# Attention phase: three rotating PSUM banks for the row-maximum scores, with the shift transpose sharing that rotation

A Trainium2 kernel in raw Bass, reviewed for correctness before it was run.

## The reference

~~~python
import numpy as np
import jax
import jax.numpy as jnp
def _softmax(x, axis=-1):
    return jax.nn.softmax(x, axis=axis)
def _gelu(x):
    return jax.nn.gelu(x, approximate=True)
def _silu(x):
    return jax.nn.silu(x)
def _sigmoid(x):
    return jax.nn.sigmoid(x)
def _layernorm(x, axis=-1, eps=1e-05):
    m = jnp.mean(x, axis=axis, keepdims=True)
    v = jnp.var(x, axis=axis, keepdims=True)
    return (x - m) / jnp.sqrt(v + eps)
def _scatter_add(tgt, idx, src, axis=0):
    return tgt.at[idx].add(src)
def _segment_sum(src, seg, n):
    return jax.ops.segment_sum(src, seg, n)
kernel_name = 'mk_seq_preln_d2_jaxref_r4_a45f63'
def setup_inputs(seed: int=0):
    np.random.seed(seed)
    _w = jnp.asarray
    def _L0_attn_setup():
        import jax, jax.numpy as jnp
        import numpy as np
        DIM = 256
        HEADS = 16
        HEAD_DIM = DIM // HEADS
        B, N = (2, 512)
        SCALE = 1.0 / np.float32(np.sqrt(DIM))
        def _split_heads(t):
            b, n, _ = t.shape
            return jnp.moveaxis(t.reshape(b, n, HEADS, HEAD_DIM), 2, 0)
        key = jax.random.key(seed)
        ks = jax.random.split(key, 9)
        s = 0.02
        return {'x': jax.random.normal(ks[0], (B, N, DIM), dtype=jnp.float32), 'Wq': jax.random.normal(ks[1], (DIM, DIM), dtype=jnp.float32) * s, 'bq': jax.random.normal(ks[2], (DIM,), dtype=jnp.float32) * s, 'Wk': jax.random.normal(ks[3], (DIM, DIM), dtype=jnp.float32) * s, 'bk': jax.random.normal(ks[4], (DIM,), dtype=jnp.float32) * s, 'Wv': jax.random.normal(ks[5], (DIM, DIM), dtype=jnp.float32) * s, 'bv': jax.random.normal(ks[6], (DIM,), dtype=jnp.float32) * s, 'Wo': jax.random.normal(ks[7], (DIM, DIM), dtype=jnp.float32) * s, 'bo': jax.random.normal(ks[8], (DIM,), dtype=jnp.float32) * s}
    _L0_attn_in = _L0_attn_setup()
    def _L0_ffn_setup():
        import jax, jax.numpy as jnp
        import numpy as np
        D_MODEL = 256
        HIDDEN = 1024
        N_ROUTING = 2
        key = jax.random.key(seed)
        ks = jax.random.split(key, 10)
        s = 0.02
        x = jax.random.normal(ks[0], (4, 1024, D_MODEL), dtype=jnp.float32)
        gate_w = jax.random.normal(ks[1], (N_ROUTING, D_MODEL), dtype=jnp.float32) * s
        w1 = jax.random.normal(ks[2], (N_ROUTING, D_MODEL, HIDDEN), dtype=jnp.float32) * s
        b1 = jax.random.normal(ks[3], (N_ROUTING, HIDDEN), dtype=jnp.float32) * s
        w2 = jax.random.normal(ks[4], (N_ROUTING, HIDDEN, D_MODEL), dtype=jnp.float32) * s
        b2 = jax.random.normal(ks[5], (N_ROUTING, D_MODEL), dtype=jnp.float32) * s
        sw1 = jax.random.normal(ks[6], (D_MODEL, HIDDEN), dtype=jnp.float32) * s
        sb1 = jax.random.normal(ks[7], (HIDDEN,), dtype=jnp.float32) * s
        sw2 = jax.random.normal(ks[8], (HIDDEN, D_MODEL), dtype=jnp.float32) * s
        sb2 = jax.random.normal(ks[9], (D_MODEL,), dtype=jnp.float32) * s
        return {'x': x, 'gate_w': gate_w, 'w1': w1, 'b1': b1, 'w2': w2, 'b2': b2, 'sw1': sw1, 'sb1': sb1, 'sw2': sw2, 'sb2': sb2}
    _L0_ffn_in = _L0_ffn_setup()
    def _L1_attn_setup():
        import jax, jax.numpy as jnp
        import numpy as np
        B, N, H = (4, 1024, 256)
        NUM_HEADS = 16
        HEAD_DIM = H // NUM_HEADS
        EPS = 1e-05
        def _layernorm(x, g, b):
            mu = jnp.mean(x, axis=-1, keepdims=True)
            var = jnp.mean(jnp.square(x - mu), axis=-1, keepdims=True)
            return (x - mu) * jax.lax.rsqrt(var + EPS) * g + b
        key = jax.random.key(seed)
        ks = jax.random.split(key, 12)
        s = 0.02
        return {'x': jax.random.normal(ks[0], (B, N, H), dtype=jnp.float32), 'w_qkv': jax.random.normal(ks[1], (3 * H, H), dtype=jnp.float32) * s, 'b_qkv': jax.random.normal(ks[2], (3 * H,), dtype=jnp.float32) * s, 'w_g1': jax.random.normal(ks[3], (HEAD_DIM, H), dtype=jnp.float32) * s, 'b_g1': jax.random.normal(ks[4], (HEAD_DIM,), dtype=jnp.float32) * s, 'w_g2': jax.random.normal(ks[5], (H, HEAD_DIM), dtype=jnp.float32) * s, 'b_g2': jax.random.normal(ks[6], (H,), dtype=jnp.float32) * s, 'w_out': jax.random.normal(ks[7], (H, H), dtype=jnp.float32) * s, 'b_out': jax.random.normal(ks[8], (H,), dtype=jnp.float32) * s, 'ln_g': jnp.ones((H,), dtype=jnp.float32), 'ln_b': jnp.zeros((H,), dtype=jnp.float32)}
    _L1_attn_in = _L1_attn_setup()
    def _L1_ffn_setup():
        import jax, jax.numpy as jnp
        import numpy as np
        B, S, D = (4, 128, 256)
        E, K, H = (64, 8, 64)
        ES, HS = (2, 512)
        key = jax.random.key(seed)
        ks = jax.random.split(key, 8)
        scale = 0.02
        rn = lambda k, shape, s: jax.random.normal(k, shape, jnp.float32) * s
        return {'x': rn(ks[0], (B, S, D), 1.0), 'router_w': rn(ks[1], (D, E), scale), 'router_b': jnp.zeros((E,), jnp.float32), 'w1': rn(ks[2], (E, D, H), scale), 'b1': jnp.zeros((E, H), jnp.float32), 'w2': rn(ks[3], (E, H, D), scale), 'b2': jnp.zeros((E, D), jnp.float32), 'sw1': rn(ks[4], (ES, D, HS), scale), 'sb1': jnp.zeros((ES, HS), jnp.float32), 'sw2': rn(ks[5], (ES, HS, D), scale), 'sb2': jnp.zeros((ES, D), jnp.float32)}
    _L1_ffn_in = _L1_ffn_setup()
    _d = {'L0_attn_x': _L0_attn_in['x'], 'L0_attn_Wq': _L0_attn_in['Wq'], 'L0_attn_bq': _L0_attn_in['bq'], 'L0_attn_Wk': _L0_attn_in['Wk'], 'L0_attn_bk': _L0_attn_in['bk'], 'L0_attn_Wv': _L0_attn_in['Wv'], 'L0_attn_bv': _L0_attn_in['bv'], 'L0_attn_Wo': _L0_attn_in['Wo'], 'L0_attn_bo': _L0_attn_in['bo'], 'L0_ffn_gate_w': _L0_ffn_in['gate_w'], 'L0_ffn_w1': _L0_ffn_in['w1'], 'L0_ffn_b1': _L0_ffn_in['b1'], 'L0_ffn_w2': _L0_ffn_in['w2'], 'L0_ffn_b2': _L0_ffn_in['b2'], 'L0_ffn_sw1': _L0_ffn_in['sw1'], 'L0_ffn_sb1': _L0_ffn_in['sb1'], 'L0_ffn_sw2': _L0_ffn_in['sw2'], 'L0_ffn_sb2': _L0_ffn_in['sb2'], 'L1_attn_w_qkv': _L1_attn_in['w_qkv'], 'L1_attn_b_qkv': _L1_attn_in['b_qkv'], 'L1_attn_w_g1': _L1_attn_in['w_g1'], 'L1_attn_b_g1': _L1_attn_in['b_g1'], 'L1_attn_w_g2': _L1_attn_in['w_g2'], 'L1_attn_b_g2': _L1_attn_in['b_g2'], 'L1_attn_w_out': _L1_attn_in['w_out'], 'L1_attn_b_out': _L1_attn_in['b_out'], 'L1_attn_ln_g': _L1_attn_in['ln_g'], 'L1_attn_ln_b': _L1_attn_in['ln_b'], 'L1_ffn_router_w': _L1_ffn_in['router_w'], 'L1_ffn_router_b': _L1_ffn_in['router_b'], 'L1_ffn_w1': _L1_ffn_in['w1'], 'L1_ffn_b1': _L1_ffn_in['b1'], 'L1_ffn_w2': _L1_ffn_in['w2'], 'L1_ffn_b2': _L1_ffn_in['b2'], 'L1_ffn_sw1': _L1_ffn_in['sw1'], 'L1_ffn_sb1': _L1_ffn_in['sb1'], 'L1_ffn_sw2': _L1_ffn_in['sw2'], 'L1_ffn_sb2': _L1_ffn_in['sb2']}
    _x0 = _d['L0_attn_x']
    _d['L0_attn_x'] = jax.random.normal(jax.random.fold_in(jax.random.key(seed), 1), (1, 4096, 256), dtype=_x0.dtype)
    del _x0
    return _d
def reference(L0_attn_x, L0_attn_Wq, L0_attn_bq, L0_attn_Wk, L0_attn_bk, L0_attn_Wv, L0_attn_bv, L0_attn_Wo, L0_attn_bo, L0_ffn_gate_w, L0_ffn_w1, L0_ffn_b1, L0_ffn_w2, L0_ffn_b2, L0_ffn_sw1, L0_ffn_sb1, L0_ffn_sw2, L0_ffn_sb2, L1_attn_w_qkv, L1_attn_b_qkv, L1_attn_w_g1, L1_attn_b_g1, L1_attn_w_g2, L1_attn_b_g2, L1_attn_w_out, L1_attn_b_out, L1_attn_ln_g, L1_attn_ln_b, L1_ffn_router_w, L1_ffn_router_b, L1_ffn_w1, L1_ffn_b1, L1_ffn_w2, L1_ffn_b2, L1_ffn_sw1, L1_ffn_sb1, L1_ffn_sw2, L1_ffn_sb2):
    def _L0_attn_ref(x, Wq, bq, Wk, bk, Wv, bv, Wo, bo):
        import jax, jax.numpy as jnp
        import numpy as np
        DIM = 256
        HEADS = 16
        HEAD_DIM = DIM // HEADS
        B, N = (2, 512)
        SCALE = 1.0 / np.float32(np.sqrt(DIM))
        def _split_heads(t):
            b, n, _ = t.shape
            return jnp.moveaxis(t.reshape(b, n, HEADS, HEAD_DIM), 2, 0)
        q = _split_heads(x @ Wq.T + bq)
        k = _split_heads(x @ Wk.T + bk)
        v = _split_heads(x @ Wv.T + bv)
        scores = jnp.einsum('hbnd,hbmd->hbnm', k, q) * SCALE
        attn = jax.nn.softmax(scores, axis=-1)
        out = jnp.einsum('hbnm,hbmd->hbnd', attn, v)
        out = jnp.moveaxis(out, 0, 2).reshape(x.shape[0], x.shape[1], DIM)
        return out @ Wo.T + bo
    def _L0_ffn_ref(x, gate_w, w1, b1, w2, b2, sw1, sb1, sw2, sb2):
        import jax, jax.numpy as jnp
        import numpy as np
        D_MODEL = 256
        HIDDEN = 1024
        N_ROUTING = 2
        B, S, D = x.shape
        xf = x.reshape(-1, D)
        gate_scores = xf @ gate_w.T
        gate_probs = jax.nn.softmax(gate_scores, axis=-1)
        top1 = jnp.argmax(gate_probs, axis=-1)
        one_hot = jax.nn.one_hot(top1, N_ROUTING, dtype=xf.dtype)
        masked = xf[None, :, :] * one_hot.T[:, :, None]
        h = jax.nn.relu(jnp.einsum('end,edh->enh', masked, w1) + b1[:, None, :])
        expert_out = jnp.einsum('enh,ehd->end', h, w2) + b2[:, None, :]
        routing_output = expert_out.sum(axis=0)
        shared = jax.nn.relu(xf @ sw1 + sb1) @ sw2 + sb2
        return (routing_output + shared).reshape(B, S, D)
    def _L1_attn_ref(x, w_qkv, b_qkv, w_g1, b_g1, w_g2, b_g2, w_out, b_out, ln_g, ln_b):
        import jax, jax.numpy as jnp
        import numpy as np
        B, N, H = (4, 1024, 256)
        NUM_HEADS = 16
        HEAD_DIM = H // NUM_HEADS
        EPS = 1e-05
        def _layernorm(x, g, b):
            mu = jnp.mean(x, axis=-1, keepdims=True)
            var = jnp.mean(jnp.square(x - mu), axis=-1, keepdims=True)
            return (x - mu) * jax.lax.rsqrt(var + EPS) * g + b
        b, n, hdim = x.shape
        qkv = jnp.einsum('bnh,oh->bno', x, w_qkv) + b_qkv
        q, k, v = jnp.split(qkv, 3, axis=-1)
        def split_heads(t):
            return t.reshape(b, n, NUM_HEADS, HEAD_DIM).transpose(0, 2, 1, 3)
        q, k, v = (split_heads(q), split_heads(k), split_heads(v))
        q = jax.nn.silu(q)
        k = jax.nn.softmax(k, axis=-2)
        if n <= HEAD_DIM:
            attn = jnp.einsum('bhnd,bhmd->bhnm', q, k)
            out = jnp.einsum('bhnm,bhmd->bhnd', attn, v)
        else:
            kv = jnp.einsum('bhnd,bhne->bhde', k, v)
            out = jnp.einsum('bhnd,bhde->bhne', q, kv)
        out = out.transpose(0, 2, 1, 3).reshape(b, n, hdim)
        out = _layernorm(out, ln_g, ln_b)
        gate_hidden = jnp.einsum('bnh,dh->bnd', x, w_g1) + b_g1
        gate = jax.nn.sigmoid(jnp.einsum('bnd,hd->bnh', gate_hidden, w_g2) + b_g2)
        out = out * gate
        out = jnp.einsum('bnh,oh->bno', out, w_out) + b_out
        return out
    def _L1_ffn_ref(x, router_w, router_b, w1, b1, w2, b2, sw1, sb1, sw2, sb2):
        import jax, jax.numpy as jnp
        import numpy as np
        B, S, D = (4, 128, 256)
        E, K, H = (64, 8, 64)
        ES, HS = (2, 512)
        b_, s_, d_ = x.shape
        xf = x.reshape(-1, d_)
        probs = jax.nn.softmax(xf @ router_w + router_b, axis=-1)
        tw, ti = jax.lax.top_k(probs, K)
        tw = tw / jnp.sum(tw, axis=-1, keepdims=True)
        def body(acc, p):
            W1, B1, W2, B2, e = p
            h = jax.nn.silu(xf @ W1 + B1) @ W2 + B2
            cw = jnp.sum(jnp.where(ti == e, tw, 0.0), axis=-1)
            return (acc + cw[:, None] * h, None)
        routed, _ = jax.lax.scan(body, jnp.zeros_like(xf), (w1, b1, w2, b2, jnp.arange(w1.shape[0])))
        def shared_mlp(W1, B1, W2, B2):
            return jax.nn.silu(xf @ W1 + B1) @ W2 + B2
        shared = jnp.sum(jax.vmap(shared_mlp)(sw1, sb1, sw2, sb2), axis=0)
        return (routed + shared).reshape(b_, s_, d_)
    x = L0_attn_x
    x = x + _L0_attn_ref(_layernorm(x, axis=-1), L0_attn_Wq, L0_attn_bq, L0_attn_Wk, L0_attn_bk, L0_attn_Wv, L0_attn_bv, L0_attn_Wo, L0_attn_bo)
    x = x + _L0_ffn_ref(_layernorm(x, axis=-1), L0_ffn_gate_w, L0_ffn_w1, L0_ffn_b1, L0_ffn_w2, L0_ffn_b2, L0_ffn_sw1, L0_ffn_sb1, L0_ffn_sw2, L0_ffn_sb2)
    x = x + _L1_attn_ref(_layernorm(x, axis=-1), L1_attn_w_qkv, L1_attn_b_qkv, L1_attn_w_g1, L1_attn_b_g1, L1_attn_w_g2, L1_attn_b_g2, L1_attn_w_out, L1_attn_b_out, L1_attn_ln_g, L1_attn_ln_b)
    x = x + _L1_ffn_ref(_layernorm(x, axis=-1), L1_ffn_router_w, L1_ffn_router_b, L1_ffn_w1, L1_ffn_b1, L1_ffn_w2, L1_ffn_b2, L1_ffn_sw1, L1_ffn_sb1, L1_ffn_sw2, L1_ffn_sb2)
    return x
_drawn_inputs = setup_inputs
def setup_inputs(seed=0):
    import zlib
    import numpy as np
    out = dict(_drawn_inputs(seed))
    spreads = {'L1_attn_ln_g': (1.0, 0.6),
     'L1_attn_ln_b': (0.0, 0.542),
     'L1_ffn_router_b': (0.0, 0.353),
     'L1_ffn_b1': (0.0, 0.8),
     'L1_ffn_b2': (0.0, 0.719),
     'L1_ffn_sb1': (0.0, 0.8),
     'L1_ffn_sb2': (0.0, 0.1)}
    factors = {'L0_attn_Wq': 8.0,
     'L0_attn_bq': 64.0,
     'L0_attn_Wk': 8.0,
     'L0_attn_bk': 8.0,
     'L0_attn_Wv': 8.0,
     'L0_attn_bv': 4.067,
     'L0_attn_Wo': 5.192,
     'L0_ffn_b1': 12.35,
     'L0_ffn_sb1': 16.877,
     'L1_attn_w_g1': 8.0,
     'L1_attn_b_g1': 64.0,
     'L1_attn_w_g2': 8.0,
     'L1_attn_b_g2': 63.64,
     'L1_attn_b_out': 3.034,
     'L1_ffn_w1': 6.338,
     'L1_ffn_w2': 5.992,
     'L0_attn_bo': 5.725,
     'L0_ffn_b2': 4.42,
     'L0_ffn_sb2': 5.208}
    for name, (base, spread) in spreads.items():
        noise = np.random.default_rng([zlib.crc32(name.encode()), seed]).standard_normal(out[name].shape)
        drawn = base * np.exp(spread * noise) if base else spread * noise
        out[name] = jnp.asarray(drawn.astype(out[name].dtype))
    for name, factor in factors.items():
        out[name] = (out[name] * factor).astype(out[name].dtype)
    return out
~~~

## The kernel before

This version passed the check below.

Parts that the change does not touch are left out, as marked.

~~~python
from contextlib import ExitStack
import concourse.bass as bass
from concourse import mybir
F32 = mybir.dt.float32
F32R = mybir.dt.float32r
BF16 = mybir.dt.bfloat16
ALU = mybir.AluOpType
ACT = mybir.ActivationFunctionType
AX = mybir.AxisListType
P = 128
D = 256
KC = D // P
T = 4096
TB = 512
NB = T // TB
TT = TB // P
HEADS = 16
HD = D // HEADS
EPS = 1e-5
def ds(i, n):
    return bass.ds(i * n, n)
def alone(eng, passed):
    eng.sem_inc(passed, 1)
def feature_major(ap):
    return ap.rearrange("(k p) n -> p k n", p=P)
def column(ap):
    return ap.rearrange("(c p) -> p c", p=P)
def product3(nc, out, w, x, first, last):
    nc.tensor.matmul(out, w[0], x[0], start=first, stop=False)
    nc.tensor.matmul(out, w[0], x[1], start=False, stop=False)
    return nc.tensor.matmul(out, w[1], x[0], start=False, stop=last)
def project3(nc, out, w, x, cols, first=True, last=True):
    for k in range(KC):
        mm = product3(nc, out, [v[:, k, cols] for v in w], [v[:, k, :] for v in x],
                      first and k == 0, last and k == KC - 1)
    return mm
class PhaseSemaphores:
    def __init__(self, nc, phase):
        self.nc, self.phase, self.held, self.from_zero = nc, phase, [], []
    def __call__(self, name, from_zero=False):
        self.held.append(self.nc.alloc_semaphore(f"{self.phase}_{name}"))
        if from_zero:
            self.from_zero.append(len(self.held) - 1)
        return self.held[-1]
    def start(self):
        for n, s in enumerate(self.held):
            if n not in self.from_zero:
                self.nc.gpsimd.sem_inc(s, FIRST)
        self.nc.all_engine_barrier()
    def __enter__(self):
        return self
    def __exit__(self, *_):
        self.nc.clear_and_free_semaphores(self.held)
        self.nc.all_engine_barrier()
FIRST = 1
def count(events):
    return events + FIRST
class LayerNorm:
    def __init__(self, name, nc, sb, sem, ones, xT, x_ready, mean_ps, var_ps):
# ... lines 60 to 117 left out
NATURAL = [("L0_attn_Wq", 2), ("L0_attn_Wk", 2), ("L0_attn_Wv", 2), ("L0_attn_Wo", 2),
           ("L1_attn_w_qkv", 6), ("L1_attn_w_out", 2)]
CHUNKS = sum(n for _, n in NATURAL)
def chunk_of(name):
    at = 0
    for n, c in NATURAL:
        if n == name:
            return at * P
        at += c
def setup_phase(nc, d, K):
    with ExitStack() as ctx:
        sb = lambda n, s, t: ctx.enter_context(nc.sbuf_tensor(n, s, t))
# ... lines 130 to 133 left out
        ps = ctx.enter_context(nc.psum_tensor("setup_ps", [P, 4, TB], F32))
# ... lines 135 to 138 left out
        GROUPS = CHUNKS // 2
        LOADS = len(NATURAL) + 2
        with nc.Block() as block:
# ... lines 142 to 161 left out
            def _(pe):
                pe.wait_ge(consts, 3)
                pe.wait_ge(loaded, 16 * LOADS)
                for g in range(GROUPS):
                    if g >= 4:
                        pe.wait_ge(lo_done, g - 3)
                    for c in range(2):
                        for k in range(KC):
                            mm = nc.tensor.transpose(
                                ps[:, g % 4, k * D + c * P:k * D + (c + 1) * P],
                                natural[:, 2 * g + c, k * P:(k + 1) * P], ident[:, :])
                    mm.then_inc(turned, 1)
                pe.wait_ge(lo_done, GROUPS)
                for k in range(KC):
                    nc.tensor.transpose(ps[:, 0, k * HD:(k + 1) * HD], g1_nat[:, k * P:(k + 1) * P],
                                        ident[0:HD, 0:HD])
                for k in range(KC):
                    mm = nc.tensor.transpose(ps[0:HD, 1, k * P:(k + 1) * P], g2_nat[:, k, :],
                                             ident[:, :])
                mm.then_inc(turned, 1)
            @block.scalar
            def _(act):
                act.wait_ge(consts, 3)
                nc.scalar.copy(K["ident_b"][:, :], ident[:, :]).then_inc(ident_b, 1)
                for g in range(GROUPS):
                    act.wait_ge(turned, g + 1)
                    nc.scalar.copy(wt_hi[:, :, g * D:(g + 1) * D],
                                   ps[:, g % 4, :].rearrange("p (k n) -> p k n", k=KC)).then_inc(hi_done, 1)
                act.wait_ge(turned, GROUPS + 1)
                nc.scalar.copy(K["g1_hi"][:, :, :],
                               ps[:, 0, 0:KC * HD].rearrange("p (k n) -> p k n", k=KC)).then_inc(hi_done, 1)
                nc.scalar.copy(K["g2_hi"][:, :], ps[0:HD, 1, 0:D]).then_inc(hi_done, 1)
            @block.vector
            def _(dve):
                for g in range(GROUPS):
                    dve.wait_ge(hi_done, g + 1)
                    nc.vector.tensor_tensor(
                        wt_lo[:, :, g * D:(g + 1) * D], ps[:, g % 4, :].rearrange("p (k n) -> p k n", k=KC),
                        wt_hi[:, :, g * D:(g + 1) * D].bitcast(F32), ALU.subtract).then_inc(lo_done, 1)
                dve.wait_ge(hi_done, GROUPS + 2)
                nc.vector.tensor_tensor(
                    K["g1_lo"][:, :, :], ps[:, 0, 0:KC * HD].rearrange("p (k n) -> p k n", k=KC),
                    K["g1_hi"][:, :, :].bitcast(F32), ALU.subtract)
                nc.vector.tensor_tensor(K["g2_lo"][:, :], ps[0:HD, 1, 0:D],
                                        K["g2_hi"][:, :].bitcast(F32), ALU.subtract)
PARTS = 3
def qkv0_phase(nc, d, K, V_all):
    with ExitStack() as ctx:
        sb = lambda n, s, t: ctx.enter_context(nc.sbuf_tensor(n, s, t))
        sem = ctx.enter_context(PhaseSemaphores(nc, "qkv0"))
        ps = lambda n, s: ctx.enter_context(nc.psum_tensor(n, s, F32))
# ... lines 213 to 218 left out
        v_bias = sb("v_bias", [P, D], F32)
        turn_ps, ln_ps = ps("turn_ps", [P, KC, TB]), ps("ln_ps", [P, 2, TB])
        qk_ps, v_ps = ps("qk_ps", [P, 2, TB]), ps("v_ps", [P, 2, TB])
        passed = sem("passed")
        x_loaded, bias_loaded, turned, xT_ready = sem("x_loaded"), sem("bias_loaded"), sem("turned0"), sem("xT_ready")
# ... lines 224 to 227 left out
        WQK = [(K["wt_hi"], K["wt_lo"])]
# ... lines 229 to 232 left out
        with nc.Block() as block:
            @block.sync
            def _(sp):
# ... lines 236 to 238 left out
                with sp.Fori(0, NB) as i:
# ... lines 240 to 243 left out
                    for c in range(4):
                        sp.wait_ge(low_ready, count(i * 4 + c + 1))
                        alone(sp, passed)
                        dst = d["QS"] if c < 2 else d["KS"]
                        sp.dma_start(
                            dst.rearrange("j (k p) n -> p k j n", p=P)[:, c % 2, :, ds(i, TB)],
# ... lines 250 to 253 left out
            def _(pe):
                with pe.Fori(0, NB) as i:
# ... lines 256 to 264 left out
                    for c in range(4):
                        if c < 2:
                            pe.wait_ge(rest_ready, count(4 * i + c))
                        else:
                            pe.wait_ge(rest_ready, count(4 * i + c - 1))
                        if c == 0:
# ... lines 271 to 284 left out
            def _(act):
                act.wait_ge(bias_loaded, count(48))
                with act.Fori(0, NB) as i:
# ... lines 288 to 292 left out
                    for c in range(4):
                        act.wait_ge(qk_done, count(4 * i + c + 1))
                        if c < 2:
                            act.wait_ge(rest_ready, count(4 * i))
                            act.wait_ge(qk_stored, count(64 * i))
                        else:
                            act.wait_ge(rest_ready, count(4 * i + c - 1))
                        bias = qk_bias[:, c:c + 1]
# ... lines 301 to 307 left out
            def _(dve):
                dve.wait_ge(bias_loaded, count(48))
                with dve.Fori(0, NB) as i:
                    ln.vector(dve, i)
                    for c in range(4):
                        dve.wait_ge(high_ready, count(4 * i + c + 1))
                        nc.vector.tensor_tensor(rest[:, c % 2, :], full[:, c % 2, :], parts[:, c, 0, :],
                                                ALU.subtract).then_inc(rest_ready, 1)
                        dve.wait_ge(mid_ready, count(4 * i + c + 1))
                        nc.vector.tensor_tensor(parts[:, c, 2, :], rest[:, c % 2, :], parts[:, c, 1, :],
                                                ALU.subtract).then_inc(low_ready, 1)
                    for t in range(TT // 2):
                        dve.wait_ge(v_done, count(2 * i + t + 1))
                        nc.vector.tensor_tensor(
                            V_all[:, bass.ds(i * TT + 2 * t, 2), :],
                            v_ps[:, t, :].rearrange("p (a n) -> p a n", a=2),
                            v_bias[:, :].unsqueeze(1).to_broadcast([P, 2, D]), ALU.add).then_inc(v_ready, 1)
MC = T // P
QUADS = MC // 4
STACK = 6 * HD
ROWS = STACK + PARTS
K_PARTS = (0, 0, 0, 1, 1, 2)
Q_PARTS = (0, 1, 2, 0, 1, 0)
SCALE = 1.0 / D ** 0.5
def attention_phase(nc, d, K, V_all):
    with ExitStack() as ctx:
        sb = lambda n, s, t: ctx.enter_context(nc.sbuf_tensor(n, s, t))
        sem = ctx.enter_context(PhaseSemaphores(nc, "att"))
        ps = lambda n, s: ctx.enter_context(nc.psum_tensor(n, s, F32))
        QST = sb("QST", [P, 2, T], BF16)
        KA = sb("KA", [P, 2, TB], BF16)
        KB = sb("KB", [P, 2, TB], BF16)
        VH = sb("VH", [P, 2, MC, 2 * HD], F32)
        PR = sb("PR", [P, 4, 2, TB], F32)
        PM = sb("PM", [P, 2, TT, NB], F32)
        neg = sb("neg", [P, 2, TT], F32)
        neg_rest = sb("neg_rest", [P, TT], F32)
        NM = sb("NM", [P, TT, 4], BF16)
        OS = sb("OS", [P, 2, TB], F32)
        OG = sb("OG", [2 * HD, 3, TB], F32)
        O2 = sb("O2", [2 * HD, 3, TB], F32)
        SB = ps("SB", [P, 2, 2, TB])
        A = ps("A", [P, 2, TB])
        PV = ps("PV", [P, TB])
        TN = ps("TN", [P, TB])
        q_loaded = [sem(f"q_loaded{i}") for i in range(2)]
        ka_loaded = [sem(f"ka_loaded{i}") for i in range(2)]
        kb_loaded = [sem(f"kb_loaded{i}") for i in range(2)]
        passed = sem("passed")
        rows_set, ones_set, vh_ready = sem("rows_set"), sem("ones_set"), sem("vh_ready")
        b_done = sem("b_done")
        a_done = sem("a_done")
        b_free = sem("b_free")
        a_free = sem("a_free")
        p_free = sem("p_free")
        os_free = sem("os_free")
        AHEAD = 2
        neg_ready, neg_high, neg_left, neg_parts = (
            sem("neg_ready"), sem("neg_high"), sem("neg_left"), sem("neg_parts"))
        shift_turned, shift_ready = sem("shift_turned"), sem("shift_ready")
        pv_read, groups_moved, half_sums, o_stored = (
            sem("pv_read"), sem("groups_moved", from_zero=True), sem("half_sums"),
            sem("o_stored", from_zero=True))
        STEPS = HEADS * NB
        UNITS = TT * NB
        LOAD = 16 * len(K_PARTS)
        def in_steps(eng, body):
            with eng.Fori(0, HEADS // 2) as pair:
                for hp in range(2):
                    with eng.Fori(0, NB // 2 - 1) as two:
                        for par in range(2):
                            body(pair * NB + two + hp * (NB // 2), pair, hp, None, par)
                    for nb in (NB - 2, NB - 1):
                        body(pair * NB + (hp * NB + nb) // 2, pair, hp, nb, nb % 2)
        sem.start()
        with nc.Block() as block:
            @block.sync
            def _(sp):
# ... lines 386 to 389 left out
                def load_k(dst, par, head, nb, signal):
                    load_stack(dst[:, par, :], "KS", K_PARTS, head, slice(nb * TB, (nb + 1) * TB),
                               signal[par])
                def head_loads(h, hp, following):
                    for nb in range(NB):
                        t = h * NB + nb
                        sp.wait_ge(b_done, count(t * (2 * QUADS)))
                        load_k(KB, (nb + 1) % 2, h if nb + 1 < NB else following, (nb + 1) % NB, kb_loaded)
                        sp.wait_ge(a_done, count((t + 1) * UNITS))
                        load_k(KA, nb % 2, h if nb + 2 < NB else following, (nb + 2) % NB, ka_loaded)
                        if nb == 0:
                            load_stack(QST[:, 1 - hp, :], "QS", Q_PARTS, following, slice(0, T),
                                       q_loaded[1 - hp])
                load_k(KA, 0, 0, 0, ka_loaded)
                load_stack(QST[:, 0, :], "QS", Q_PARTS, 0, slice(0, T), q_loaded[0])
                load_k(KA, 1, 0, 1, ka_loaded)
                load_k(KB, 0, 0, 0, kb_loaded)
                with sp.Fori(0, HEADS // 2 - 1) as pair:
                    for hp in range(2):
                        head_loads(pair * 2 + hp, hp, pair * 2 + (hp + 1))
                head_loads(HEADS - 2, 0, HEADS - 1)
                head_loads(HEADS - 1, 1, 0)
            @block.tensor
            def _(pe):
                def unit_a(block, u, par, slot):
                    i, j = divmod(u, NB)
                    pe.wait_ge(a_free, count(block * UNITS + (u + 1)))
                    nc.tensor.matmul(A[:, u % 2, :], KA[0:STACK, par, i * P:(i + 1) * P],
                                     QST[0:STACK, slot, j * TB:(j + 1) * TB],
                                     start=True, stop=True).then_inc(a_done, 1)
                def chunk_b(step, m, par, slot):
                    pair, e = divmod(m, 2)
                    if e == 0:
                        pe.wait_ge(b_free, count(step * (2 * QUADS) + (pair + 1)))
                    mm = nc.tensor.matmul(SB[:, pair % 2, e, :], QST[0:ROWS, slot, m * P:(m + 1) * P],
                                          KB[0:ROWS, par, :], start=True, stop=True)
                    if e == 1:
                        mm.then_inc(b_done, 1)
                def values(step, q, slot):
                    if q == 0:
                        pe.wait_ge(pv_read, count(step))
                    pe.wait_ge(b_free, count(step * (2 * QUADS) + (AHEAD + 2 * q + 2)))
                    for r in range(4):
                        m = 4 * q + r
                        mm = nc.tensor.matmul(PV[32 * r:32 * r + 32, :], VH[:, slot, m, :],
                                              PR[:, m // 2 % 4, r % 2, :],
                                              start=(q == 0), stop=(q == QUADS - 1))
                    mm.then_inc(p_free, 1)
                def turn_shift(block):
                    pe.wait_ge(neg_parts, count(block + 1))
                    pe.wait_ge(shift_ready, count(block))
                    for i in range(TT):
                        mm = nc.tensor.matmul(TN[STACK:ROWS, i * P:(i + 1) * P], NM[:, i, 0:PARTS],
                                              K["ident_b"][:, :], start=True, stop=True)
                    mm.then_inc(shift_turned, 1)
                def step(half, pair, hp, nb, par):
                    t = half * 2 + par
                    for q in range(1, QUADS + 1):
                        a_block, a_par = (t + 1, 1 - par) if q < 6 else (t + 2, par)
                        a_next = nb == NB - 1 or (nb == NB - 2 and q >= 6)
                        a_slot = 1 - hp if a_next else hp
                        if q == 6:
                            pe.wait_ge(ka_loaded[par], count((half + 2) * LOAD))
                            if nb == NB - 2:
                                pe.wait_ge(q_loaded[1 - hp], count((pair + (hp + 1)) * LOAD))
                        b_next = q == QUADS
                        if b_next:
                            pe.wait_ge(kb_loaded[1 - par], count((half + (par + 1)) * LOAD))
                            pe.wait_ge(shift_ready, count(t + 2))
                        for r in range(4):
                            chunk_b(t + 1 if b_next else t, 4 * (q % QUADS) + r,
                                    1 - par if b_next else par, 1 - hp if b_next and nb == NB - 1 else hp)
                            unit_a(a_block, 4 * ((q + 2) % QUADS) + r, a_par, a_slot)
                        if q == 1:
                            pe.wait_ge(vh_ready, count(pair * 2 + (hp + 1)))
                        values(t, q - 1, hp)
                        if q == 6:
                            turn_shift(t + 1)
                pe.wait_ge(rows_set, count(1))
                pe.wait_ge(q_loaded[0], count(LOAD))
                pe.wait_ge(ka_loaded[0], count(LOAD))
                for u in range(UNITS):
                    unit_a(0, u, 0, 0)
                pe.wait_ge(ka_loaded[1], count(LOAD))
                for u in range(8):
                    unit_a(1, u, 1, 0)
                turn_shift(0)
                pe.wait_ge(kb_loaded[0], count(LOAD))
                pe.wait_ge(shift_ready, count(1))
                for r in range(4):
                    chunk_b(0, r, 0, 0)
                    unit_a(1, 8 + r, 1, 0)
                in_steps(pe, step)
            @block.scalar
            def _(act):
                def exp_pair(step, pair):
                    if pair % 2 == 0:
                        act.wait_ge(p_free, count(step * QUADS + (pair // 2 + 1)))
                    act.wait_ge(b_done, count(step * (2 * QUADS) + (pair + 1)))
                    nc.scalar.activation(PR[:, pair % 4, :, :], SB[:, pair % 2, :, :], ACT.Exp,
                                         scale=SCALE).then_inc(b_free, 1)
                def place_shift(block, par):
                    act.wait_ge(shift_turned, count(block + 1))
                    nc.scalar.copy(KB[STACK:ROWS, par, :], TN[STACK:ROWS, :]).then_inc(shift_ready, 1)
                def step(half, pair, hp, nb, par):
                    t = half * 2 + par
                    for q in range(1, QUADS):
                        exp_pair(t, 2 * q)
                        if q == QUADS - 1:
                            place_shift(t + 1, 1 - par)
                        exp_pair(t, 2 * q + 1)
                    exp_pair(t + 1, 0)
                    exp_pair(t + 1, 1)
                    act.wait_ge(p_free, count((t + 1) * QUADS + AHEAD))
                    act.wait_ge(os_free, count(t + 1))
                    nc.scalar.copy(OS[:, par, :], PV[:, :]).then_inc(pv_read, 1)
                act.sem_inc(b_free, AHEAD)
                place_shift(0, 0)
                exp_pair(0, 0)
                exp_pair(0, 1)
                in_steps(act, step)
            @block.vector
            def _(dve):
                def unit_max(block, u, par):
                    dve.wait_ge(a_done, count(block * UNITS + (u + 1)))
                    i, j = divmod(u, NB)
                    nc.vector.tensor_reduce(PM[:, par, i, j:j + 1], A[:, u % 2, :], AX.X,
                                            ALU.max).then_inc(a_free, 1)
                def block_max(block, par):
                    for u in range(UNITS):
                        unit_max(block, u, par)
                    dve.wait_ge(a_free, count((block + 1) * UNITS + AHEAD))
                    nc.vector.tensor_reduce(neg[:, par, :], PM[:, par, :, :], AX.X, ALU.max,
                                            negate=True).then_inc(neg_ready, 1)
                nc.vector.memset(QST[STACK:ROWS, :, :], 1.0).then_inc(rows_set, 1)
                dve.sem_inc(a_free, AHEAD)
                with dve.Fori(0, STEPS // 2) as two:
                    for par in range(2):
                        block_max(two * 2 + par, par)
                block_max(STEPS, 0)
                for u in range(12):
                    unit_max(STEPS + 1, u, 1)
            @block.gpsimd
            def _(pool):
                def values_of(head, slot):
                    nc.gpsimd.tensor_copy(VH[:, slot, :, 0:HD],
                                          V_all[:, :, bass.ds(head * HD, HD)]).then_inc(vh_ready, 1)
                def shift_parts(block, par):
                    pool.wait_ge(neg_ready, count(block + 1))
                    pool.wait_ge(shift_turned, count(block))
                    alone(pool, passed)
                    nc.gpsimd.tensor_copy(NM[:, :, 0], neg[:, par, :]).then_inc(neg_high, 1)
                    pool.wait_ge(neg_high, count(block * 2 + 1))
                    nc.gpsimd.tensor_tensor(neg_rest[:, :], neg[:, par, :], NM[:, :, 0],
                                            ALU.subtract).then_inc(neg_left, 1)
                    pool.wait_ge(neg_left, count(block + 1))
                    alone(pool, passed)
                    nc.gpsimd.tensor_copy(NM[:, :, 1], neg_rest[:, :]).then_inc(neg_high, 1)
                    pool.wait_ge(neg_high, count(block * 2 + 2))
                    nc.gpsimd.tensor_tensor(NM[:, :, 2], neg_rest[:, :], NM[:, :, 1],
                                            ALU.subtract).then_inc(neg_parts, 1)
                def step(t, h, hp, nb, par, block_of_head, next_head):
                    shift_parts(t + 1, 1 - par)
                    if next_head is not None:
                        pool.wait_ge(p_free, count(h * (NB * QUADS) + AHEAD))
                        alone(pool, passed)
                        values_of(next_head, 1 - hp)
                    pool.wait_ge(pv_read, count(t + 1))
                    pool.wait_ge(os_free, count(t + AHEAD))
                    alone(pool, passed)
                    for g in range(3):
# ... lines 561 to 568 left out
                    nc.gpsimd.tensor_tensor(O2[:, 2, :], O2[:, 0, :], O2[:, 1, :],
                                            ALU.add).then_inc(os_free, 1)
                    pool.wait_ge(os_free, count(t + 1 + AHEAD))
                    alone(pool, passed)
                    cols = bass.ds(block_of_head * TB, TB)
# ... lines 574 to 576 left out
                    pool.wait_ge(o_stored, (t + 1) * 32)
                pool.sem_inc(p_free, AHEAD)
                pool.sem_inc(os_free, AHEAD)
                nc.gpsimd.memset(VH[:, :, :, HD:2 * HD], 1.0).then_inc(ones_set, 1)
                pool.wait_ge(ones_set, count(1))
                values_of(0, 0)
                shift_parts(0, 0)
                with pool.Fori(0, HEADS // 2 - 1) as pair:
                    for hp in range(2):
                        for nb in range(NB):
                            step(pair * (2 * NB) + (hp * NB + nb), pair * 2 + hp, hp, None, nb % 2, nb,
                                 pair * 2 + (hp + 1) if nb == 0 else None)
                for hp in range(2):
                    h = HEADS - 2 + hp
                    for nb in range(NB):
                        step(h * NB + nb, h, hp, None, nb % 2, nb, h + 1 if nb == 0 and hp == 0 else None)
def cut_weights(nc, name, items, width):
    with ExitStack() as ctx:
        raw = ctx.enter_context(nc.sbuf_tensor(f"{name}_raw", [P, 2, width], F32))
# ... lines 596 to 598 left out
        def staged(n, like):
            a, b = like.shape[1], like.shape[2]
            return raw[0:like.shape[0], n % 2, 0:a * b].rearrange("p (a b) -> p a b", a=a)
        with nc.Block() as block:
            @block.sync
# ... lines 604 to 619 left out
HID = 1024
HC = HID // P
EXPERTS0 = 3
def ffn0_phase(nc, d, K):
    with ExitStack() as wctx:
        wsb = lambda n, s, t: wctx.enter_context(nc.sbuf_tensor(n, s, t))
# ... lines 626 to 634 left out
def ffn0_blocks(nc, d, K, w1, w2):
    with ExitStack() as ctx:
        sb = lambda n, s, t: ctx.enter_context(nc.sbuf_tensor(n, s, t))
        sem = ctx.enter_context(PhaseSemaphores(nc, "ffn0"))
        ps = lambda n, s: ctx.enter_context(nc.psum_tensor(n, s, F32))
# ... lines 640 to 650 left out
        gate = [sb(f"gate_{p}", [P, KC, P], F32R) for p in ("hi", "lo")]
        proj_ps, ln_ps = ps("proj_ps", [P, KC, TB]), ps("f0_ln_ps", [P, 2, TB])
        h_ps, y_ps = ps("h_ps", [P, 2, TB]), ps("y_ps", [P, KC, TB])
        (consts, diffed, num_loaded, x_loaded, rden, o_full, o_hi, o_lo, proj_done, x1_ready, gate_done,
         masks, h_done, full_ready, hi_ready, lo_ready, y_used, y_done, x2_ready, x2_stored) = (
# ... lines 656 to 661 left out
        C = EXPERTS0 * HC
        CONST_LOADS = 16 * 9
        sem.start()
        with nc.Block() as block:
# ... lines 666 to 688 left out
            def _(pe):
                def hidden(i, c):
                    e = c // HC
                    x = (ln.hi, ln.lo) if e == 0 else masked[e - 1]
                    if c == HC:
                        pe.wait_ge(masks, count(4 * (i + 1)))
                    pe.wait_ge(hi_ready, count(C * i + c - 1)) if c else pe.wait_ge(hi_ready, count(C * i))
                    project3(nc, h_ps[:, c % 2, :], [w[:, e, :, :] for w in w1], x,
                             slice(c % HC * P, (c % HC + 1) * P)).then_inc(h_done, 1)
# ... lines 698 to 722 left out
            def _(act):
# ... lines 724 to 727 left out
                with act.Fori(0, NB) as i:
# ... lines 729 to 731 left out
                    for c in range(C):
                        act.wait_ge(h_done, count(C * i + c + 1))
                        if c == 0:
                            act.wait_ge(y_used, count(C * i))
                        elif c >= 2:
                            act.wait_ge(y_used, count(C * i + c - 1))
                        nc.scalar.activation(h_full[:, c % 2, :], h_ps[:, c % 2, :], ACT.Relu,
# ... lines 739 to 790 left out
def qkv1_phase(nc, d, K, R):
    with ExitStack() as ctx:
        sb = lambda n, s, t: ctx.enter_context(nc.sbuf_tensor(n, s, t))
        sem = ctx.enter_context(PhaseSemaphores(nc, "qkv1"))
        ps = lambda n, s: ctx.enter_context(nc.psum_tensor(n, s, F32))
# ... lines 796 to 799 left out
        v_bias = sb("p1_v_bias", [P, D], F32)
        ln_ps, qk_ps, v_ps, g_ps = (ps(n, [P, 2, TB]) for n in ("p1_ln_ps", "p1_qk_ps", "p1_v_ps", "p1_g_ps"))
        (consts, x_loaded, qk_done, qk_ready, gh_done, gh_full_ready, gh_hi_ready, gh_lo_ready, g_done,
         g_ready, v_done, v_ready) = (sem(n) for n in (
# ... lines 804 to 809 left out
        with nc.Block() as block:
# ... lines 811 to 850 left out
            def _(act):
                act.wait_ge(consts, count(64))
                with act.Fori(0, NB) as i:
# ... lines 854 to 860 left out
                    for c in range(4):
                        act.wait_ge(qk_done, count(4 * i + c + 1))
                        dst = R["Q1"] if c < 2 else R["K1"]
                        nc.scalar.activation(dst[:, c % 2, ds(i, TB)], qk_ps[:, c % 2, :],
                                             ACT.Silu if c < 2 else ACT.Identity,
                                             bias=qk_bias[:, c:c + 1]).then_inc(qk_ready, 1)
                    for c in range(KC):
# ... lines 868 to 884 left out
def kv1_phase(nc, d, K, R):
    with ExitStack() as ctx:
        sb = lambda n, s, t: ctx.enter_context(nc.sbuf_tensor(n, s, t))
        sem = ctx.enter_context(PhaseSemaphores(nc, "kv1"))
        ps = lambda n, s: ctx.enter_context(nc.psum_tensor(n, s, F32))
# ... lines 890 to 892 left out
        kv_full = sb("kv_full", [P, KC, P], F32)
        turn_ps, kv_ps = ps("k_turn_ps", [P, 2, TB]), ps("kv_ps", [P, KC, TB])
        copied_even = sem("copied_even")
        mask_set, max_ready, exp_ready, turned, copied_odd, kv_done, r_ready, full_ready, hi_ready = (
            sem(n) for n in ("mask", "max", "exp", "turned", "copied_odd", "done", "r", "full", "hi"))
        PAIRS = MC // 2
        with nc.Block() as block:
# ... lines 900 to 912 left out
            def _(dve):
                for k in range(KC):
                    nc.vector.tensor_reduce(neg_max[:, k:k + 1], R["K1"][:, k, :], AX.X, ALU.max,
                                            negate=True).then_inc(max_ready, 1)
                for m in range(1, PAIRS, 2):
# ... lines 918 to 967 left out
def out1_phase(nc, d, K, R):
    with ExitStack() as ctx:
        sb = lambda n, s, t: ctx.enter_context(nc.sbuf_tensor(n, s, t))
        sem = ctx.enter_context(PhaseSemaphores(nc, "out1"))
        ps = lambda n, s: ctx.enter_context(nc.psum_tensor(n, s, F32))
# ... lines 973 to 975 left out
        gain, offset, bias = (sb(n, [P, KC], F32) for n in ("ln_gain", "ln_offset", "b_out"))
        att_ps, ln_ps, out_ps = ps("att_ps", [P, KC, TB]), ps("o1_ln_ps", [P, 2, TB]), ps("out_ps", [P, KC, TB])
        (consts, x_loaded, q_hi, q_lo, att_done, o_ready, affine, gated, out_done, x3_ready, x3_stored) = (
            sem(n) for n in ("consts", "x_loaded", "q_hi", "q_lo", "att_done", "o_ready", "affine",
# ... lines 980 to 1046 left out
E = 64
TOP = 8
EH = 64
PAIRS = E * EH // P
SH = 1024
SC = SH // P
def moe_phase(nc, d, K):
    with ExitStack() as wctx:
        wsb = lambda n, s, t: wctx.enter_context(nc.sbuf_tensor(n, s, t))
# ... lines 1056 to 1064 left out
        G = 16
# ... lines 1066 to 1084 left out
def moe_blocks(nc, d, K, w1, w2, s1, s2, rw):
    with ExitStack() as ctx:
        sb = lambda n, s, t: ctx.enter_context(nc.sbuf_tensor(n, s, t))
        sem = ctx.enter_context(PhaseSemaphores(nc, "moe"))
        ps = lambda n, s: ctx.enter_context(nc.psum_tensor(n, s, F32))
# ... lines 1090 to 1101 left out
        b2 = [sb(f"m_b2_{p}", [P, D], F32R) for p in ("hi", "lo")]
        turn_ps, h_ps, c_ps, y_ps = (ps(n, [P, 2, TB]) for n in ("m_turn", "m_h", "m_c", "m_y"))
        (consts, pick_set, b_cut, x_ready, x_used, logit_done, logit_ready, max_ready, cent_ready, exp_ready,
         best_ready, drop_ready, kept_ready, sum_ready, r_ready, cw_ready, cw_turned, cw_hi, cw_lo, h_done,
# ... lines 1106 to 1116 left out
        C = SC + PAIRS
        sem.start()
        with nc.Block() as block:
# ... lines 1120 to 1136 left out
            def _(pool):
# ... lines 1138 to 1144 left out
                with pool.Fori(0, NB) as i:
                    for p in range(PAIRS):
                        if p < 2:
                            pool.wait_ge(spread, count(PAIRS * i))
                        else:
                            pool.wait_ge(spread, count(PAIRS * i + p - 1))
                        alone(pool, passed)
# ... lines 1152 to 1156 left out
            def _(pe):
                def hidden(i, c):
                    pe.wait_ge(hi_ready, count(C * i + max(c - 1, 0)))
                    if c < SC:
                        w, cols = s1, slice(c * P, (c + 1) * P)
                    else:
                        w, cols = w1, slice((c - SC) * P, (c - SC + 1) * P)
                    project3(nc, h_ps[:, c % 2, :], w, (ln.hi, ln.lo), cols).then_inc(h_done, 1)
# ... lines 1165 to 1172 left out
                def output(i, c):
                    w, k = (s2, c) if c < SC else (w2, c - SC)
                    pe.wait_ge(lo_ready, count(C * i + c + 1))
                    if c == 0:
# ... lines 1177 to 1249 left out
            def _(dve):
# ... lines 1251 to 1255 left out
                with dve.Fori(0, NB) as i:
# ... lines 1257 to 1262 left out
                    dve.wait_ge(logit_ready, count(i + 1))
                    nc.vector.tensor_reduce(row_max[:, :], logits[:, :, :], AX.X, ALU.max).then_inc(max_ready, 1)
                    dve.wait_ge(max_ready, count(i + 1))
                    nc.vector.tensor_tensor(logits[:, :, :], logits[:, :, :],
# ... lines 1267 to 1274 left out
                    for t in range(TT):
                        nc.vector.match_replace(dropped[:, t, :], best[:, t, :], logits[:, t, :],
                                                0.0).then_inc(drop_ready, 1)
                    nc.vector.tensor_reduce(row_sum[:, :], best[:, :, :], AX.X, ALU.add).then_inc(sum_ready, 1)
                    dve.wait_ge(sum_ready, count(i + 1))
                    nc.vector.reciprocal(row_sum[:, :], row_sum[:, :]).then_inc(r_ready, 1)
# ... lines 1281 to 1313 left out
def scratch(nc):
    t = lambda n, s, dt: nc.dram_tensor(n, s, dt).ap()
# ... lines 1316 to 1318 left out
def program(nc, d):
    d = {**d, **scratch(nc)}
    with ExitStack() as ctx:
        sb = lambda n, s, t: ctx.enter_context(nc.sbuf_tensor(n, s, t))
        K = {"ident": sb("ident", [P, P], F32), "ident_b": sb("ident_b", [P, P], BF16),
             "ones": sb("ones", [P, P], F32), "eps": sb("eps", [P, 1], F32)}
        with ExitStack() as weights:
            wsb = lambda n, s: weights.enter_context(nc.sbuf_tensor(n, s, F32R))
# ... lines 1327 to 1330 left out
            with ExitStack() as att:
                V_all = att.enter_context(nc.sbuf_tensor("V_all", [P, MC, D], F32))
# ... lines 1333 to 1335 left out
            with ExitStack() as layer1:
                rsb = lambda n, s, t: layer1.enter_context(nc.sbuf_tensor(n, s, t))
                R = {n: rsb(n, [P, KC, T], F32) for n in ("Q1", "K1", "G1")}
# ... lines 1339 to 1344 left out
def kernel(**inputs):
# ... lines 1346 to 1350 left out
    for name, value in inputs.items():
        a = np.ascontiguousarray(value)
        arrays[f"in_{name}"] = a
        d[name] = nc.dram_tensor(f"in_{name}", a.shape, mybir.dt.from_np(a.dtype), kind="ExternalInput").ap()
    d["out"] = nc.dram_tensor("out_0", (1, T, D), F32, kind="ExternalOutput").ap()
# ... lines 1356 to 1359 left out
~~~

## The change

The change deepens the buffering of the score units that feed the row maxima from two PSUM banks to three. The third bank comes from dropping the separate `TN` bank: the shift transpose takes one slot in a 33-slot rotation of `A`, fixed by `a_slot` and `TURN_SLOT`. Waits on `a_free` and `shift_ready` are adjusted around that slot. The transpose and its copy into `KB` are also moved slightly earlier in the PE and ScalarE streams.

~~~diff
--- before.py
+++ after.py
@@ -328,8 +328,12 @@
 ROWS = STACK + PARTS
 K_PARTS = (0, 0, 0, 1, 1, 2)
 Q_PARTS = (0, 1, 2, 0, 1, 0)
 SCALE = 1.0 / D ** 0.5
+A_BANKS = 3
+TURN_SLOT = 24
+def a_slot(u):
+    return u - 12 if u >= 12 else u + TURN_SLOT - 4 + (u >= 4)
 def attention_phase(nc, d, K, V_all):
     with ExitStack() as ctx:
         sb = lambda n, s, t: ctx.enter_context(nc.sbuf_tensor(n, s, t))
         sem = ctx.enter_context(PhaseSemaphores(nc, "att"))
@@ -346,11 +350,11 @@
         OS = sb("OS", [P, 2, TB], F32)
         OG = sb("OG", [2 * HD, 3, TB], F32)
         O2 = sb("O2", [2 * HD, 3, TB], F32)
         SB = ps("SB", [P, 2, 2, TB])
-        A = ps("A", [P, 2, TB])
+        A = ps("A", [P, A_BANKS, TB])
         PV = ps("PV", [P, TB])
-        TN = ps("TN", [P, TB])
+        TN = A[:, TURN_SLOT % A_BANKS, :]
         q_loaded = [sem(f"q_loaded{i}") for i in range(2)]
         ka_loaded = [sem(f"ka_loaded{i}") for i in range(2)]
         kb_loaded = [sem(f"kb_loaded{i}") for i in range(2)]
         passed = sem("passed")
@@ -412,10 +416,16 @@
             @block.tensor
             def _(pe):
                 def unit_a(block, u, par, slot):
                     i, j = divmod(u, NB)
-                    pe.wait_ge(a_free, count(block * UNITS + (u + 1)))
-                    nc.tensor.matmul(A[:, u % 2, :], KA[0:STACK, par, i * P:(i + 1) * P],
+                    before = a_slot(u) - TURN_SLOT
+                    if before == A_BANKS:
+                        pe.wait_ge(shift_ready, count(block))
+                    elif 0 < before < A_BANKS:
+                        pe.wait_ge(a_free, count(block * UNITS + (u + 2)))
+                    else:
+                        pe.wait_ge(a_free, count(block * UNITS + (u + 1)))
+                    nc.tensor.matmul(A[:, a_slot(u) % A_BANKS, :], KA[0:STACK, par, i * P:(i + 1) * P],
                                      QST[0:STACK, slot, j * TB:(j + 1) * TB],
                                      start=True, stop=True).then_inc(a_done, 1)
                 def chunk_b(step, m, par, slot):
                     pair, e = divmod(m, 2)
@@ -436,9 +446,9 @@
                                               start=(q == 0), stop=(q == QUADS - 1))
                     mm.then_inc(p_free, 1)
                 def turn_shift(block):
                     pe.wait_ge(neg_parts, count(block + 1))
-                    pe.wait_ge(shift_ready, count(block))
+                    pe.wait_ge(a_free, count((block + 1) * UNITS + (2 + A_BANKS)))
                     for i in range(TT):
                         mm = nc.tensor.matmul(TN[STACK:ROWS, i * P:(i + 1) * P], NM[:, i, 0:PARTS],
                                               K["ident_b"][:, :], start=True, stop=True)
                     mm.then_inc(shift_turned, 1)
@@ -461,20 +471,22 @@
                                     1 - par if b_next else par, 1 - hp if b_next and nb == NB - 1 else hp)
                             unit_a(a_block, 4 * ((q + 2) % QUADS) + r, a_par, a_slot)
                         if q == 1:
                             pe.wait_ge(vh_ready, count(pair * 2 + (hp + 1)))
-                        values(t, q - 1, hp)
                         if q == 6:
                             turn_shift(t + 1)
+                        values(t, q - 1, hp)
                 pe.wait_ge(rows_set, count(1))
                 pe.wait_ge(q_loaded[0], count(LOAD))
                 pe.wait_ge(ka_loaded[0], count(LOAD))
                 for u in range(UNITS):
                     unit_a(0, u, 0, 0)
                 pe.wait_ge(ka_loaded[1], count(LOAD))
-                for u in range(8):
+                for u in range(4):
                     unit_a(1, u, 1, 0)
                 turn_shift(0)
+                for u in range(4, 8):
+                    unit_a(1, u, 1, 0)
                 pe.wait_ge(kb_loaded[0], count(LOAD))
                 pe.wait_ge(shift_ready, count(1))
                 for r in range(4):
                     chunk_b(0, r, 0, 0)
@@ -493,11 +505,11 @@
                     nc.scalar.copy(KB[STACK:ROWS, par, :], TN[STACK:ROWS, :]).then_inc(shift_ready, 1)
                 def step(half, pair, hp, nb, par):
                     t = half * 2 + par
                     for q in range(1, QUADS):
-                        exp_pair(t, 2 * q)
                         if q == QUADS - 1:
                             place_shift(t + 1, 1 - par)
+                        exp_pair(t, 2 * q)
                         exp_pair(t, 2 * q + 1)
                     exp_pair(t + 1, 0)
                     exp_pair(t + 1, 1)
                     act.wait_ge(p_free, count((t + 1) * QUADS + AHEAD))
@@ -512,18 +524,18 @@
             def _(dve):
                 def unit_max(block, u, par):
                     dve.wait_ge(a_done, count(block * UNITS + (u + 1)))
                     i, j = divmod(u, NB)
-                    nc.vector.tensor_reduce(PM[:, par, i, j:j + 1], A[:, u % 2, :], AX.X,
+                    nc.vector.tensor_reduce(PM[:, par, i, j:j + 1], A[:, a_slot(u) % A_BANKS, :], AX.X,
                                             ALU.max).then_inc(a_free, 1)
                 def block_max(block, par):
                     for u in range(UNITS):
                         unit_max(block, u, par)
-                    dve.wait_ge(a_free, count((block + 1) * UNITS + AHEAD))
+                    dve.wait_ge(a_free, count((block + 1) * UNITS + A_BANKS))
                     nc.vector.tensor_reduce(neg[:, par, :], PM[:, par, :, :], AX.X, ALU.max,
                                             negate=True).then_inc(neg_ready, 1)
                 nc.vector.memset(QST[STACK:ROWS, :, :], 1.0).then_inc(rows_set, 1)
-                dve.sem_inc(a_free, AHEAD)
+                dve.sem_inc(a_free, A_BANKS)
                 with dve.Fori(0, STEPS // 2) as two:
                     for par in range(2):
                         block_max(two * 2 + par, par)
                 block_max(STEPS, 0)
~~~

## The check

The check is the build for the chip, then a run in the instruction-level simulator with its race detector on. The run must end, and the outputs must be finite and agree with the reference within bounds. The ways it can end:

A. it passes
B. a data race: two accesses to the same memory (SBUF, PSUM or DRAM) that nothing orders, a PSUM bank conflict among them
C. a semaphore race: a wait that different increments can meet, or an increment or clear that is not ordered with a wait and can change what the wait sees
D. deadlock or hang: instructions wait on each other for ever, whether the build finds the cycle, the simulator stops, or the run times out
E. NaN or inf turns up in an output or on the way
F. wrong values: finite, but they differ from the reference by more than the check allows
G. a read of memory that was never written or still holds another tile's data, or an access out of bounds
H. the build refuses the kernel: no space, an operand or instruction that the hardware rules do not allow, or a check of the builder such as low-precision accumulation
I. the chip stops the program with an error

## The review, before the run

**Rotation.** UNITS is 32. A step emits u=12..31 of block t+1 (slots 0..19), then u=0..3 of block t+2 (slots 20..23), the turn (slot 24) and u=4..11 (slots 25..32). That is 33 slots, divisible by 3, so banks continue from step to step. The prologue emits block 0, then (1, 0..3), `turn_shift(0)`, (1, 4..7) and (1, 8..11), which is the same order. PE and DVE both index with `a_slot(u) % A_BANKS`.

**Reuse of `A` banks.** `a_free` starts at count(3), so a wait for count(n+1) means units up to n-3 are consumed. This is right wherever the previous three slots are all units.
- u=4 and u=5 (slots 25, 26) reuse slots 22 and 23, held by u=2 and u=3, which is n-2. Their `u + 2` wait gives exactly that.
- u=6 (slot 27) reuses the turn slot. `pe.wait_ge(shift_ready, count(block))` with block=t+2 needs t+2 copies, so `place_shift(t+1)` is included.
- u=7 reuses slot 25 (u=4), which is n-3.
- u=12..14 reuse slots 30..32, held by u=9..11.

**Turn slot.** Slot 24 reuses slot 21, unit (block+1, 1). Its consumption brings `a_free` to count((block+1)*32+2+3), which is the new wait. The removed `shift_ready` wait is replaced by the one at u=6, which precedes the next turn.

**Block 0, least trusted.** No turn precedes u=6 there, and its wait is only count(0). Its bank 0 was last read for u=1. The wait at u=5 already required units 0..3 consumed, and PE is in order, so the write is ordered.

**PSUM.** SB takes 4 banks, A 3 and PV 1, which is all 8. The Trainium skill's PSUM page says different engines must not overlap in one bank and quadrant. While ScalarE reads bank 0 for the shift, PE writes only slots 25 and 26 in banks 1 and 2, and DVE reads banks 1 and 2. All turn and unit matmuls use start=True, stop=True. The copy reads rows 96..98 over 512 columns, all written by four 128-column products.

**Deadlock.**
- `turn_shift(t+1)` needs `neg_parts`, which needs `block_max(t+1)`. Its units were emitted by q=5. Units (t+2, 0..1) were emitted at q=6, and DVE waits on nothing but PE and itself.
- Pool must have finished step t-1, whose inputs were issued by PE and ScalarE before this point.
- ScalarE reaches `place_shift(t+1)` after pairs 12 and 13. Pair 12 needs `values(t,4)`, issued at q=5, so moving `values(t,5)` behind the turn is harmless.
- Pair 14 needs `values(t,5)`, which follows the turn and does not need the copy.
- `chunk_b` for pairs 14 and 15 needs exponentials up to 13, all before `place_shift`. The q=7 stall at u=6 therefore clears.

**Other buffers.**
- `KB` rows 96..98 are written earlier, but their last readers were step t-1's `chunk_b`, and ScalarE waited on `b_done` for them.
- `neg` is overwritten two blocks later, after a turn that waited on `neg_parts`.
- `NM` stays guarded by `shift_turned`.
- `KA`, `QST`, `PR` and `PV` keep their orders, since unit, chunk and value sequences are each unchanged.

**Semaphores.** `a_free` is raised only by DVE after the start, and `shift_ready` only by ScalarE. The `block_max` wait becomes (block+1)*32+3, matching the new head start. At the tail, DVE takes block 128 and 12 units of block 129. The final u=6 wait is count(129), met by `place_shift(128)`.

**Names and shapes.** `step` binds a local `a_slot`, but `unit_a` is not nested in `step` and resolves the module function. `TN` is now a view, and slicing views is already done in `project3`. Partition start 96 is unchanged.

**Numerics.** The maxima and shifts are the same values from the same operands.

A 93%, B 2%, C 1%, D 2%, E 0.3%, F 0.7%, G 0.3%, H 0.5%, I 0.2%

Forecast: A

## The result

The version passed the check.

## Which parts matter

Each of these was run through the same check:

- the change without its part at lines 350 to 417 (from `A = ps("A", [P, 2, TB])`) of the kernel before: was refused by the build ("IndexError: index 2 for dimension 1 is out of range [0, 2) for [128, 2, 512]. Note bass does not support negative indexing. /   line 517, in attention_phase: @block.vector /   line 534, in _: block_max(two * 2 + par, par)")
- the change without its part at lines 440 to 468 (from `pe.wait_ge(shift_ready, count(block))`) of the kernel before: failed with a data race ("PsumBankConflict: PSUM bank conflict (core 0): PE WRITE(A) and the earlier DVE READ(A) both use PSUM bank 4, partitions 96-127, and nothing orders them: the earlier instruction is DVE instruction #158 and engine PE is only synchronized with DVE instructions through #157. Two engines may not access one 2048-byte PSUM bank within the same 32-partition quadrant at the same time, reads included and whether or not their bytes overlap (here partitions 0-127 on DVE and 96-98 on PE): the bank is one single-ported RAM per partition and the hardware does not arbit")
- the change without its part at lines 521 to 525 (from `dve.wait_ge(a_free, count((block + 1) * UNITS + AHEAD))`) of the kernel before: passed the check

## Why

The version passed, so the question is what holds it together. Three runs with a part left out decide some of it; the rest is reading.

**The turn's bank.** `TN` is now `A[:, TURN_SLOT % A_BANKS, :]`, bank 0 of `A`. Slot 24 follows slot 21, which is unit 1 of block+1. `A` has three banks in rotation and `a_free` starts three above FIRST. So `pe.wait_ge(a_free, count((block + 1) * UNITS + (2 + A_BANKS)))` means units 0 and 1 of that block have been reduced.

The older waits do not give this. `neg_parts` reaches back only to the block's own maxima. The last unit issued, u=3, waited for consumption through u=0 only.

The run without lines 440 to 468 put back the `shift_ready` wait and failed with a PSUM bank conflict. PE wrote `A` on partitions 96-98 of bank 4 while an earlier DVE read was unordered, PE being synchronized "only" one instruction short. `SB` takes four banks, so bank 4 fits bank 0 of `A` if banks are laid out in order of declaration. The gap of one fits the count above. That run also restored the old order of `values` and `turn_shift`; the conflict it names belongs to the wait.

**The units after the turn.** Units 4 and 5 take slots 25 and 26 and reuse the banks of units 2 and 3. That is two units back, because the turn used a slot. The `u + 2` wait asks for exactly that. Unit 6 takes slot 27 and follows the turn itself, so it waits on `shift_ready`, which the ScalarE copy raises. With `u + 1` in place of `u + 2`, unit 4 could write the bank while unit 2 is being reduced (not run). Without the `shift_ready` case, PE could write bank 0 during the copy (not run).

**The head start.** The run without lines 521 to 525 kept `AHEAD` in both the increment and the `block_max` wait, and passed. With a start of 2 every `a_free` wait on PE demands one more reduced unit. The turn then needs unit 2, and units 4 and 5 need units 3 and 4, all issued earlier, so these waits do not stall for ever. Raising the start from 2 to 3 is therefore about look-ahead, not safety.

The two must agree, however. An increment of 2 with a wait of `A_BANKS` would leave DVE waiting for a count its own reductions cannot reach (not run). An increment of 3 with a wait of `AHEAD` would let the final reduction start before the last maximum is written (not run).

**Deadlock.** In the q=7 group PE issues the chunk that ends pair 14, then unit 6, then the chunk that ends pair 15. Unit 6 waits for `place_shift(t + 1, 1 - par)`. ScalarE issues that copy before `exp_pair(t, 2 * q)`, so it depends on nothing PE issues after unit 6. Had the copy come after pair 15, PE would hold at unit 6 while ScalarE waited for a chunk behind it (not run).

**Allocation and indices.** The run without lines 350 to 417 was refused with an index error on a two-bank `A`. It shows only that the new DVE index needs the third bank; it says nothing about ordering.

**Not settled.** No run isolates the `u + 2` wait, the `shift_ready` wait at unit 6, the split prologue, or the moves of `values` and `place_shift`. No timing is shown.

## On a chip

The Trainium skill's PSUM page says the chip does not arbitrate two engines in one bank and quadrant but raises an error and may return wrong data, so the `A` bank shared by PE, DVE and ScalarE rests on these semaphores there too. A simulator pass shows them sufficient in the simulator's model; nothing shown is a run on a chip, or says whether the third bank saves time.

## The review in hindsight

The forecast was right, and the step that decided it was the slot arithmetic: "Slot 24 reuses slot 21, unit (block+1, 1). Its consumption brings `a_free` to count((block+1)*32+2+3), which is the new wait." The run that put the old wait back failed on a PE write to `A` against an unordered DVE read, the hazard that sentence closes.

The ordering work around units 4 to 6 and the order of `place_shift` against pairs 14 and 15 was done with numbers and agrees with the code. No run tests those places one by one.

The review called the block 0 case of unit 6 the least trusted place and closed it through the unit 5 wait; the pass is consistent with that.

It treated the head start of 3 as something the `block_max` wait must match, which is correct. It did not say that a start of 2 in both the increment and the `block_max` wait would also pass, which the third run shows; for a verdict on this version that was not needed.

## What to carry to other kernels

When a second kind of work takes a slot in a buffer rotation, write out the slots around it and find, for each one, the previous holder and that holder's last reader. The waits just after the inserted slot reach back by a different number of units than the rest, and the inserted write needs its own wait on the bank's last reader unless an earlier wait on its engine already covers that reader. A wait that protected a private PSUM bank may not protect a shared one: here, putting it back gave a bank conflict. A head start smaller than the number of buffers makes each unchanged producer wait ask for more finished work, as in the passing run with `AHEAD`; check then that no wait asks for work issued behind it. Here a start of 1 would make unit 4 wait for its own reduction (not run).
